# A change to a kernel

A Trainium2 kernel in Tile for eight cores. Each change is traced through the code before it is run; then its result is given, and at the end why.

## The inputs

From the reference program:

~~~python
kernel_name = 'mk_decoder_postln_d1_seqx_r4_3c0ffb'
~~~

The reference program's inputs, by name, type and shape, before any split over the cores:

~~~text
x: bfloat16 [16, 512, 256]
ctx_512: bfloat16 [16, 64, 128]
L0_attn_pre_norm_w: bfloat16 [256]
L0_attn_in_proj_w: bfloat16 [768, 256]
L0_attn_short_w: bfloat16 [768, 1, 3]
L0_attn_short_b: bfloat16 [768]
L0_attn_log_poles: bfloat16 [256, 16, 1]
L0_attn_residues: bfloat16 [256, 16]
L0_attn_D_skip: bfloat16 [256]
L0_attn_out_proj_w: bfloat16 [256, 256]
L0_attn_post_norm_w: bfloat16 [256]
L0_attn_l1_w: bfloat16 [672, 256]
L0_attn_l2_w: bfloat16 [672, 256]
L0_attn_l3_w: bfloat16 [256, 672]
L0_xattn_Wk: bfloat16 [256, 256]
L0_xattn_bk: bfloat16 [256]
L0_xattn_Wq: bfloat16 [256, 256]
L0_xattn_bq: bfloat16 [256]
L0_xattn_Wv: bfloat16 [256, 256]
L0_xattn_bv: bfloat16 [256]
L0_xattn_Wck: bfloat16 [128, 256]
L0_xattn_bck: bfloat16 [256]
L0_xattn_Wcq: bfloat16 [256, 256]
L0_xattn_bcq: bfloat16 [256]
L0_xattn_Wcv: bfloat16 [128, 256]
L0_xattn_bcv: bfloat16 [256]
L0_xattn_Wp: bfloat16 [256, 256]
L0_xattn_bp: bfloat16 [256]
L0_ffn_U1: bfloat16 [256, 64]
L0_ffn_V1: bfloat16 [64, 1024]
L0_ffn_b1: bfloat16 [1024]
L0_ffn_U2: bfloat16 [1024, 64]
L0_ffn_V2: bfloat16 [64, 256]
L0_ffn_b2: bfloat16 [256]
~~~

## The kernel

This version passes the check below.

~~~python
from contextlib import ExitStack
import concourse.bass as bass
import concourse.tile as tile
from concourse import mybir
from concourse.libnrt import (
    PhysicalAddress,
    get_dma_mask_from_physical,
    logical_to_physical_core_id,
)
BF = mybir.dt.bfloat16
F32 = mybir.dt.float32
I32 = mybir.dt.int32
ACTF = mybir.ActivationFunctionType
ALU = mybir.AluOpType
AX = mybir.AxisListType
POOL = mybir.EngineType.Pool
def input_shard_spec():
    ax = ("core_a", "core_b", "hbm")
    return {"x": (ax, None, None), "ctx_512": (ax, None, None)}
class Kern:
    def __init__(self, tc, ins, outs):
        self.tc, self.nc, self.ins, self.outs = tc, tc.nc, ins, outs
        self.ev = 0
    def order(self, cur, prev):
        if prev is not None:
            self.tc.add_manual_dep(
                cur.ins,
                prev.ins.name,
                mybir.DependencyInfo(mybir.DependencyClass.NoSync, mybir.DependencyReason.DATA),
                reason="psum bank group order",
            )
    def mm(self, chain, out, lhsT, rhs, start, stop, **kw):
        i = self.nc.tensor.matmul(out, lhsT=lhsT, rhs=rhs, start=start, stop=stop, **kw)
        self.order(i, chain[0])
        chain[0] = i
        return i
    def tr(self, chain, out, in_, ident):
        i = self.nc.tensor.transpose(out, in_, ident)
        self.order(i, chain[0])
        chain[0] = i
        return i
    def evict(self, out, in_, scale=None):
        nc = self.nc
        self.ev += 1
        if self.ev % 2:
            if scale is None:
                nc.vector.tensor_copy(out, in_)
            else:
                nc.vector.tensor_scalar(out, in_, scale, None, op0=ALU.mult)
        else:
            if scale is None:
                nc.scalar.copy(out, in_)
            else:
                nc.scalar.activation(out, in_, ACTF.Copy, scale=scale)
def kernel(tc, ins, outs):
    nc = tc.nc
    K = Kern(tc, ins, outs)
    order, mm, tr, evict = K.order, K.mm, K.tr, K.evict
    out = outs[0]
    V, A, P = nc.vector, nc.scalar, nc.gpsimd
    L = "L0_attn_"
    X = "L0_xattn_"
    Fp = "L0_ffn_"
    with ExitStack() as es:
        cst = es.enter_context(tc.tile_pool(name="cst", bufs=1))
        wk = es.enter_context(tc.tile_pool(name="wk", bufs=2))
        dram = es.enter_context(tc.tile_pool(name="dram", bufs=1, space=bass.MemoryType.DRAM))
        ps = es.enter_context(tc.tile_pool(name="ps", bufs=4, space=bass.MemoryType.PSUM))
        def C(shape, dt, name):
            return cst.tile(shape, dt, name=name)
        es1 = ExitStack()
        p1 = es1.enter_context(tc.tile_pool(name="p1", bufs=1))
        def C1(shape, dt, name, tag=None):
            return p1.tile(shape, dt, name=name, tag=tag or name)
        ident = C([128, 128], BF, "ident")
        P.memset(ident[:], 1.0)
        P.affine_select(out=ident[:], in_=ident[:], pattern=[[-1, 128]], compare_op=ALU.is_equal,
                        fill=0.0, base=0, channel_multiplier=1)
        pio = C([128, 1], I32, "pio")
        P.iota(pio[:], pattern=[[0, 1]], base=0, channel_multiplier=1)
        taui = C([128, 33], I32, "taui")
        P.iota(taui[:], pattern=[[1, 33]], base=0, channel_multiplier=0)
        nhalf = C([128, 8], F32, "nhalf")
        P.memset(nhalf[:], -0.5)
        zt = C1([32, 256], BF, "zt")
        P.memset(zt[:], 0.0)
        Tm = C1([128, 4, 32, 64], BF, "Tm")
        Bm = C1([128, 2, 32, 128], BF, "Bm")
        Cm = C1([128, 32, 4, 32], BF, "Cm")
        V.memset(Cm[:].rearrange("p b c e -> p (b c e)").bitcast(F32), 0.0)
        P.memset(Bm[:].rearrange("p a b c -> p (a b c)").bitcast(F32), 0.0)
        xs = [C([128, 4, 256], BF, f"x{b}") for b in range(2)]
        def load_x(b):
            nc.sync.dma_start(out=xs[b][:], in_=ins["x"][b].rearrange("(j p) c -> p j c", p=128))
        load_x(0)
        win = C1([128, 6, 256], BF, "win")
        nc.scalar.dma_start(out=win[:], in_=ins[L + "in_proj_w"].rearrange("(m p) c -> p m c", p=128))
        load_x(1)
        swr = C1([6, 384], BF, "swr")
        nc.sync.dma_start(out=swr[:], in_=ins[L + "short_w"].rearrange("(m p) o k -> m (p o k)", p=128))
        vrA = C1([8, 128], BF, "vrA")
        nc.sync.dma_start(out=vrA[0:6, :], in_=ins[L + "short_b"].rearrange("(m p) -> m p", p=128))
        nc.sync.dma_start(out=vrA[6:8, :], in_=ins[L + "pre_norm_w"].rearrange("(m p) -> m p", p=128))
        lp = C([128, 2, 16], BF, "lp")
        nc.sync.dma_start(out=lp[:], in_=ins[L + "log_poles"].rearrange("(h p) s o -> p h (s o)", p=128))
        rs = C([128, 2, 16], BF, "rs")
        nc.sync.dma_start(out=rs[:], in_=ins[L + "residues"].rearrange("(h p) s -> p h s", p=128))
        lpB = C1([128, 2, 512], BF, "lpB")
        lpv = ins[L + "log_poles"].rearrange("(h q d) s o -> q h (d s o)", q=4, d=32)
        rB = C1([128, 2, 512], BF, "rB")
        rv = ins[L + "residues"].rearrange("(h q d) s -> q h (d s)", q=4, d=32)
        for q in range(4):
            nc.sync.dma_start(out=lpB[32 * q : 32 * q + 32], in_=lpv[q].unsqueeze(0).broadcast_to([32, 2, 512]))
        for q in range(4):
            nc.sync.dma_start(out=rB[32 * q : 32 * q + 32], in_=rv[q].unsqueeze(0).broadcast_to([32, 2, 512]))
        vrB = C1([24, 128], BF, "vrB")
        rows = [(0, 2, L + "post_norm_w"), (2, 2, L + "D_skip"), (4, 2, X + "bq"), (6, 2, X + "bk"), (8, 2, X + "bcq"),
                (10, 2, X + "bck"), (12, 8, Fp + "b1"), (20, 2, X + "bv"), (22, 2, X + "bcv")]
        for i, (o, n, name) in enumerate(rows):
            nc.sync.dma_start(out=vrB[o : o + n, :], in_=ins[name].rearrange("(m p) -> m p", p=128))
        wout = C1([128, 2, 256], BF, "wout")
        nc.sync.dma_start(out=wout[:], in_=ins[L + "out_proj_w"].rearrange("(m p) c -> p m c", p=128))
        w12 = []
        for i, n in enumerate(("l1_w", "l2_w")):
            t = C1([112, 6, 256], BF, n)
            nc.sync.dma_start(out=t[:], in_=ins[L + n].rearrange("(m p) c -> p m c", p=112))
            w12.append(t)
        w3 = C1([128, 2, 672], BF, "w3")
        nc.sync.dma_start(out=w3[:], in_=ins[L + "l3_w"].rearrange("(m p) f -> p m f", p=128))
        W = {}
        for n in ("Wq", "Wk", "Wv", "Wcq", "Wp"):
            t = C([128, 2, 256], BF, n)
            nc.sync.dma_start(out=t[:], in_=ins[X + n].rearrange("(k p) c -> p k c", p=128))
            W[n] = t
        for n in ("Wck", "Wcv"):
            t = C([128, 256], BF, n)
            nc.sync.dma_start(out=t[:], in_=ins[X + n][:, :])
            W[n] = t
        ctx = C([128, 128], BF, "ctx")
        nc.sync.dma_start(out=ctx[:], in_=ins["ctx_512"].rearrange("b t c -> (b t) c"))
        U1 = C([128, 2, 64], BF, "U1")
        nc.sync.dma_start(out=U1[:], in_=ins[Fp + "U1"].rearrange("(k p) r -> p k r", p=128))
        V1 = C([64, 1024], BF, "V1")
        nc.sync.dma_start(out=V1[:], in_=ins[Fp + "V1"][:, :])
        U2 = C([128, 8, 64], BF, "U2")
        nc.sync.dma_start(out=U2[:], in_=ins[Fp + "U2"].rearrange("(k p) r -> p k r", p=128))
        V2 = C([64, 256], BF, "V2")
        nc.sync.dma_start(out=V2[:], in_=ins[Fp + "V2"][:, :])
        bpB = C([128, 256], BF, "bpB")
        nc.sync.dma_start(out=bpB[:], in_=ins[X + "bp"].rearrange("(o c) -> o c", o=1).broadcast_to([128, 256]))
        b2B = C([128, 256], BF, "b2B")
        nc.sync.dma_start(out=b2B[:], in_=ins[Fp + "b2"].rearrange("(o c) -> o c", o=1).broadcast_to([128, 256]))
        pti = C([128, 3], I32, "pti")
        V.tensor_scalar(pti[:, 0:1], pio[:], 31, None, op0=ALU.bitwise_and)
        V.tensor_scalar(pti[:, 1:2], pio[:], 4, 1, op0=ALU.logical_shift_right, op1=ALU.bitwise_and)
        V.tensor_scalar(pti[:, 2:3], pio[:], 4, 7, op0=ALU.logical_shift_right, op1=ALU.bitwise_and)
        ptf = C([128, 3], F32, "ptf")
        V.tensor_copy(ptf[:], pti[:])
        t31 = C([128, 1], F32, "t31")
        V.tensor_scalar(t31[:], ptf[:, 0:1], -1.0, 31.0, op0=ALU.mult, op1=ALU.add)
        hm = C([128, 2], F32, "hm")
        V.tensor_scalar(hm[:, 0:1], ptf[:, 1:2], -1.0, 1.0, op0=ALU.mult, op1=ALU.add)
        V.tensor_copy(hm[:, 1:2], ptf[:, 1:2])
        hmask = C([128, 8], F32, "hmask")
        for i in range(8):
            V.tensor_scalar(hmask[:, i : i + 1], ptf[:, 2:3], float(i), None, op0=ALU.is_equal)
        tau = C([128, 33], F32, "tau")
        V.tensor_scalar(tau[:], taui[:], -1.0, 32.0, op0=ALU.mult, op1=ALU.add)
        def rsqrt(dst, src, mul, eps, n):
            t = wk.tile([128, 4], F32, tag="rsq", name="rsq", bufs=4)
            V.tensor_scalar(t[:, :n], src, mul, eps, op0=ALU.mult, op1=ALU.add)
            P.tensor_tensor(dst, t[:, :n], nhalf[:, :n], op=ALU.pow)
        ptv = ps.tile([128, 26], BF, tag="mm", name="ptv")
        ch = [None]
        for k in range(3):
            tr(ch, ptv[:, 6 * k : 6 * k + 6], swr[:].rearrange("m (p k) -> m k p", k=3)[:, k, :], ident[0:6, 0:6])
        tr(ch, ptv[:, 18:26], vrA[:], ident[0:8, 0:8])
        vA = C([128, 26], F32, "vA")
        V.tensor_copy(vA[:], ptv[:])
        prew = vA[:, 24:26]
        def sw(k, m):
            return vA[:, 6 * k + m : 6 * k + m + 1]
        def sb(m):
            return vA[:, 18 + m : 19 + m]
        xnT = C1([128, 2, 2, 514], BF, "xnT")
        V.memset(xnT[:, :, :, 0:2], 0.0)
        for b in range(2):
            rstd = wk.tile([128, 4], F32, tag="rstd", name="rstd")
            ss = wk.tile([128, 4], F32, tag="ss", name="ss")
            junk = wk.tile([128, 256], BF, tag="junk", name="junk")
            for j in range(4):
                if j < 2:
                    A.activation(junk[:], xs[b][:, j, :], ACTF.Square, accum_out=ss[:, j : j + 1])
                else:
                    st = wk.tile([128, 6], F32, tag="st", name="st", bufs=4)
                    mv = wk.tile([128, 2], F32, tag="mv1", name="mv", bufs=4)
                    V.bn_stats(st[:], xs[b][:, j, :])
                    V.bn_aggr(mv[:], st[:])
                    m2 = wk.tile([128, 1], F32, tag="m2", name="m2", bufs=4)
                    V.tensor_tensor(m2[:], mv[:, 0:1], mv[:, 0:1], op=ALU.mult)
                    V.tensor_scalar(ss[:, j : j + 1], m2[:], mv[:, 1:2], 256.0, op0=ALU.add, op1=ALU.mult)
            rsqrt(rstd[:], ss[:], 1.0 / 256, 1e-6, 4)
            xn = wk.tile([128, 4, 256], BF, tag="xn", name="xn")
            for j in range(4):
                xlast = V.tensor_scalar(xn[:, j, :], xs[b][:, j, :], rstd[:, j : j + 1], None, op0=ALU.mult)
            pt = ps.tile([128, 2, 512], BF, tag="mm", name="pt")
            ch = [None]
            for k in range(2):
                for j in range(4):
                    tr(ch, pt[:, k, 128 * j : 128 * j + 128], xn[:, j, 128 * k : 128 * k + 128], ident[:])
            for k in range(2):
                evict(xnT[:, k, b, 2:514], pt[:, k, :])
        diag = C1([128, 2, 3, 128], BF, "diag")
        inT3 = C1([128, 2, 2, 384], BF, "inT3")
        for m in range(2):
            for k in range(3):
                V.tensor_scalar(diag[:, m, k, :], ident[:], sw(k, 4 + m), None, op0=ALU.mult)
            for k in range(2):
                pt = ps.tile([128, 384], F32, tag="mm", name="ptw")
                mm([None], pt[:], win[:, 4 + m, 128 * k : 128 * k + 128], diag[:, m].rearrange("p a b -> p (a b)"), True, True)
                evict(inT3[:, k, m, :], pt[:], scale=prew[:, k : k + 1])
        inT = C1([128, 2, 512], BF, "inT")
        for k in range(2):
            pt = ps.tile([128, 512], BF, tag="mm", name="ptw")
            ch = [None]
            for m in range(4):
                tr(ch, pt[:, 128 * m : 128 * m + 128], win[:, m, 128 * k : 128 * k + 128], ident[:])
            evict(inT[:, k, :], pt[:], scale=prew[:, k : k + 1])
        ptb = ps.tile([128, 24], BF, tag="mm", name="ptb")
        tr([None], ptb[:], vrB[:], ident[0:24, 0:24])
        vB = C([128, 24], F32, "vB")
        V.tensor_copy(vB[:], ptb[:])
        postw = vB[:, 0:2]
        P.memset(Tm[:].rearrange("p a b c -> p (a b c)").bitcast(F32), 0.0)
        lpf = C1([128, 2, 16], F32, "lpf")
        V.tensor_copy(lpf[:], lp[:])
        rsf = C1([128, 2, 16], F32, "rsf")
        V.tensor_copy(rsf[:], rs[:])
        E1 = C1([128, 2, 32, 16], F32, "E1")
        for h in range(2):
            P.tensor_tensor(E1[:, h], lpf[:, h, :].unsqueeze(1).broadcast_to([128, 32, 16]),
                            tau[:, 1:33].unsqueeze(2).broadcast_to([128, 32, 16]), op=ALU.mult)
        A.activation(E1[:], E1[:], ACTF.Exp)
        hh = C1([128, 2, 32], F32, "hh")
        for h in range(2):
            i = V.tensor_tensor(E1[:, h], E1[:, h], rsf[:, h, :].unsqueeze(1).broadcast_to([128, 32, 16]), op=ALU.mult)
            order(i, xlast)
            V.tensor_reduce(hh[:, h, :], E1[:, h], axis=AX.X, op=ALU.add)
        V.tensor_tensor(hh[:, :, 31], hh[:, :, 31], vB[:, 2:4], op=ALU.add)
        hb = C1([128, 64], BF, "hb")
        V.tensor_copy(hb[:], hh[:].rearrange("p a b -> p (a b)"))
        hT = C1([128, 64], BF, "hT")
        V.transpose(hT[:], hb[:])
        HP = dram.tile([4, 64, 64], BF, name="HP")
        nc.scalar.dma_start(out=HP[:, 32:64, :].rearrange("q a b -> a q b"), in_=zt[:].rearrange("a (q b) -> a q b", q=4))
        for q in range(4):
            (nc.sync, nc.scalar)[q % 2].dma_start(out=HP[q, 0:32, :], in_=hT[32 * q : 32 * q + 32, :])
        hp0 = HP[:]
        for q in range(4):
            src = bass.AP(tensor=hp0.tensor, offset=hp0.offset + q * 4096, ap=[[64, 32], [1, 2048]])
            (nc.sync, nc.scalar)[q % 2].dma_start(out=Tm[32 * q : 32 * q + 32, q, :, :].rearrange("p a b -> p (a b)"), in_=src)
        Bd = C1([128, 2, 32, 16], BF, "Bd")
        Bdf = Bd[:].rearrange("p a b c -> p (a b c)")
        A.activation(Bdf, lpB[:].rearrange("p a b -> p (a b)"), ACTF.Exp, scale=t31[:, 0:1])
        V.tensor_tensor(Bdf, Bdf, rB[:].rearrange("p a b -> p (a b)"), op=ALU.mult)
        for q in range(4):
            for h in range(2):
                P.tensor_copy(Bm[32 * q : 32 * q + 32, h, :, 32 * q + 16 * h : 32 * q + 16 * h + 16],
                              Bd[32 * q : 32 * q + 32, h])
        lp2 = C([128, 32], F32, "lp2")
        V.transpose(lp2[:], lpf[:].rearrange("p a b -> p (a b)"))
        EC = C1([128, 32, 32], F32, "EC")
        P.tensor_tensor(EC[:], lp2[:].unsqueeze(2).broadcast_to([128, 32, 32]),
                        tau[:, 0:32].unsqueeze(1).broadcast_to([128, 32, 32]), op=ALU.mult)
        Cd = C1([128, 32, 32], BF, "Cd")
        A.activation(Cd[:], EC[:], ACTF.Exp)
        for q in range(4):
            (V, P)[q % 2].tensor_copy(Cm[32 * q : 32 * q + 32, :, q, :], Cd[32 * q : 32 * q + 32])
        pd = C([128, 32], F32, "pd")
        A.activation(pd[:], lp2[:], ACTF.Exp, scale=32.0)
        dec = C1([128, 32, 2, 16], F32, "dec")
        P.tensor_copy(dec[:].rearrange("p d b c -> p d (b c)"), pd[:].unsqueeze(2).broadcast_to([128, 32, 32]))
        P.memset(dec[:, :, :, 0], 0.0)
        x2s = C1([128, 2, 2, 512], BF, "x2s")
        U = C1([128, 2, 32, 2, 16], BF, "U")
        def proj1(m, b):
            pz = ps.tile([128, 512], F32, tag="mm", name="pz")
            ch = [None]
            for k in range(2):
                mm(ch, pz[:], inT[:, k, 128 * m : 128 * m + 128], xnT[:, k, b, 2:514], k == 0, k == 1)
            return pz
        for b in range(2):
            for h in range(2):
                pz = ps.tile([128, 512], F32, tag="mm", name="pz")
                ch = [None]
                for k in range(2):
                    for t in range(3):
                        mm(ch, pz[:], inT3[:, k, h, 128 * t : 128 * t + 128], xnT[:, k, b, t : t + 512],
                           k == 0 and t == 0, k == 1 and t == 2)
                v = wk.tile([128, 512], BF, tag="v", name="v")
                A.activation(v[:], pz[:], ACTF.Identity, bias=sb(4 + h))
                m = 2 + h
                pz = proj1(m, b)
                a = wk.tile([128, 512], BF, tag="xv", name="a")
                A.activation(a[:], pz[:], ACTF.Identity, scale=sw(2, m), bias=sb(m))
                for k in (1, 0):
                    s = 2 - k
                    V.scalar_tensor_tensor(a[:, s:512], pz[:, 0 : 512 - s], sw(k, m), a[:, s:512], op0=ALU.mult, op1=ALU.add)
                V.tensor_tensor(a[:], a[:], v[:], op=ALU.mult)
                V.transpose(U[:, h, :, b, :].rearrange("p d c -> p c d"), a[:].rearrange("p (c t) -> p c t", t=32))
        for b in range(2):
            for h in range(2):
                pz = proj1(h, b)
                t2 = x2s[:, h, b, :]
                A.activation(t2, pz[:], ACTF.Identity, scale=sw(2, h), bias=sb(h))
                for k in (1, 0):
                    s = 2 - k
                    tk = wk.tile([128, 512], BF, tag="tk", name="tk", bufs=4)
                    A.activation(tk[:], pz[:], ACTF.Copy, scale=sw(k, h))
                    P.tensor_tensor(t2[:, s:512], t2[:, s:512], tk[:, 0 : 512 - s], op=ALU.add)
        SB = C1([128, 32, 2, 16], BF, "SB")
        SBm = [C1([128, 32, 2, 16], BF, f"SBm{h}") for h in range(2)]
        for d0 in range(2):
            pS = ps.tile([128, 16, 32], F32, tag="mm", name="pS")
            ch = [None]
            for d in range(16):
                for h in range(2):
                    mm(ch, pS[:, d, :], Bm[:, h, 16 * d0 + d, :],
                       U[:, h, 16 * d0 + d].rearrange("p b c -> p (b c)"), h == 0, h == 1)
            dsl = slice(16 * d0, 16 * d0 + 16)
            V.tensor_tensor_scan(SB[:, dsl].rearrange("p d b c -> p (d b c)"),
                                 dec[:, dsl].rearrange("p d b c -> p (d b c)"),
                                 pS[:].rearrange("p d n -> p (d n)"), 0.0, op0=ALU.mult, op1=ALU.add)
            for h in range(2):
                V.tensor_scalar(SBm[h][:, dsl], SB[:, dsl], hm[:, h : h + 1], None, op0=ALU.mult)
        yT = C([128, 2, 2, 512], BF, "yT")
        for h in range(2):
            pY = ps.tile([128, 32, 2, 16], F32, tag="big", name="pY", bufs=2)
            ch = [None]
            for d in range(32):
                mm(ch, pY[:, d].rearrange("p b c -> p (b c)"), Tm[:].rearrange("p q t g -> p (q t) g")[:, :, h * 32 + d],
                   U[:, h, d].rearrange("p b c -> p (b c)"), d % 16 == 0, False, skip_group_check=True)
            for d in range(32):
                mm(ch, pY[:, d, :, 1:16], Cm[:, d].rearrange("p q t -> p (q t)"), SBm[h][:, d, :, 0:15],
                   False, True, skip_group_check=True)
            for b in range(2):
                yc = wk.tile([128, 512], F32, tag="yc", name="yc")
                V.transpose(yc[:].rearrange("p (c t) -> p c t", t=32), pY[:, :, b, :].rearrange("p d c -> p c d"))
                (V, P)[b].tensor_tensor(yT[:, h, b, :].rearrange("p (c t) -> p c t", t=32), yc[:].rearrange("p (c t) -> p c t", t=32)[:, :, ::-1],
                                x2s[:, h, b, :].rearrange("p (c t) -> p c t", t=32), op=ALU.mult)
        outT = C([128, 2, 256], BF, "outT")
        pt = ps.tile([128, 2, 256], BF, tag="mm", name="ptw")
        ch = [None]
        for m in range(2):
            for k in range(2):
                tr(ch, pt[:, k, 128 * m : 128 * m + 128], wout[:, m, 128 * k : 128 * k + 128], ident[:])
        evict(outT[:], pt[:])
        lT = []
        for i in range(2):
            t = C([128, 2, 672], BF, f"lT{i}")
            for k in range(2):
                pt = ps.tile([128, 672], BF, tag="mm", name="ptw")
                ch = [None]
                for m in range(6):
                    tr(ch, pt[:, 112 * m : 112 * m + 112], w12[i][:, m, 128 * k : 128 * k + 128], ident[0:112, 0:112])
                evict(t[:, k, :], pt[:], scale=postw[:, k : k + 1])
            lT.append(t)
        l3T = C([112, 6, 256], BF, "l3T")
        for f0 in range(2):
            pt = ps.tile([112, 3, 256], BF, tag="mm", name="ptw")
            ch = [None]
            for f in range(3):
                for m in range(2):
                    tr(ch, pt[:, f, 128 * m : 128 * m + 128],
                       w3[:, m, 112 * (3 * f0 + f) : 112 * (3 * f0 + f) + 112], ident[:])
            evict(l3T[:, 3 * f0 : 3 * f0 + 3, :], pt[:])
        es1.close()
        at = es.enter_context(tc.tile_pool(name="at", bufs=2, reuse_waits="tile"))
        fin = C([128, 2, 4, 256], BF, "fin")
        every = C([128, 8, 2, 4, 256], BF, "every")
        Vaug = C([128, 2, 4, 16, 17], BF, "Vaug")
        P.memset(Vaug[:, :, :, :, 16:17], 1.0)
        ctxT = C([128, 2, 2, 64], BF, "ctxT")
        kcm = C([128, 2, 2, 4, 2, 64], BF, "kcm")
        Vc = C([128, 2, 8, 34], BF, "Vc")
        row0 = C([128, 256], BF, "row0")
        def cross_kv():
            pt = ps.tile([128, 128], BF, tag="mm", name="ptw")
            tr([None], pt[:], ctx[:], ident[:])
            for r in range(2):
                evict(ctxT[:, :, r, :], pt[:].rearrange("p (b t) -> p b t", b=2))
            for g in range(2):
                pk = ps.tile([128, 2, 64], F32, tag="mm", name="pk")
                mm([None], pk[:].rearrange("p b t -> p (b t)"), W["Wck"][:, 128 * g : 128 * g + 128],
                   ctxT[:, :, 0, :], True, True)
                kf = wk.tile([128, 2, 64], BF, tag="kf", name="kf")
                V.tensor_scalar(kf[:], pk[:], vB[:, 10 + g : 11 + g], None, op0=ALU.add)
                for i in range(8):
                    V.tensor_scalar(kcm[:, :, g, i // 2, i % 2, :], kf[:], hmask[:, i : i + 1], None, op0=ALU.mult)
            P.memset(Vc[:], 0.0)
            P.memset(Vc[0:64, :, :, 16:17], 1.0)
            P.memset(Vc[64:128, :, :, 33:34], 1.0)
            for b in range(2):
                pv = ps.tile([128, 8, 2, 16], F32, tag="mm", name="pvc")
                mm([None], pv[:].rearrange("p a e d -> p (a e d)"), ctxT[:, b].rearrange("p r t -> p (r t)"),
                   W["Wcv"][:], True, True)
                V.tensor_copy(Vc[0:64, b, :, 0:16], pv[0:64, :, 0, :])
                A.copy(Vc[64:128, b, :, 17:33], pv[64:128, :, 1, :])
            bvs = C([128, 2], F32, "bvs")
            V.tensor_tensor(bvs[:], vB[:, 20:22], vB[:, 22:24], op=ALU.add)
            bvr = C([128, 2, 128], BF, "bvr")
            V.tensor_copy(bvr[:], bvs[:].unsqueeze(2).broadcast_to([128, 2, 128]))
            pb = ps.tile([128, 256], F32, tag="mm", name="pb")
            ch = [None]
            for k in range(2):
                mm(ch, pb[:], bvr[:, k, :], W["Wp"][:, k, :], k == 0, k == 1)
            V.tensor_tensor(row0[:], pb[:], bpB[:], op=ALU.add)
        def layer_norm(pr, dst):
            mv = wk.tile([128, 2, 2], F32, tag="mv", name="mv", bufs=4)
            for i in range(2):
                st = wk.tile([128, 6], F32, tag="st", name="st", bufs=4)
                V.bn_stats(st[:], pr[:, i, :])
                V.bn_aggr(mv[:, i, :], st[:])
            rstd = wk.tile([128, 2], F32, tag="lrstd", name="lrstd", bufs=4)
            rsqrt(rstd[:], mv[:, :, 1], 1.0, 1e-5, 2)
            for i in range(2):
                V.tensor_scalar(dst[:, i, :], pr[:, i, :], mv[:, i, 0:1], rstd[:, i : i + 1],
                                op0=ALU.subtract, op1=ALU.mult)
        def transposed(src, name):
            t = at.tile([128, 2, 512], BF, tag="aT", name=name, bufs=2)
            pt = ps.tile([128, 2, 512], BF, tag="mm", name="pt")
            ch = [None]
            for k in range(2):
                for j in range(4):
                    tr(ch, pt[:, k, 128 * j : 128 * j + 128], src[:, j, 128 * k : 128 * k + 128], ident[:])
            evict(t[:, 0, :], pt[:, 0, :])
            evict(t[:, 1, :], pt[:, 1, :])
            return t
        x1s = []
        achain = [None]
        def actf(*args, **kw):
            i = A.activation(*args, **kw)
            order(i, achain[0])
            achain[0] = i
        def mlp_stage(b):
            y = at.tile([128, 4, 256], BF, tag="y", name="y")
            sxy = at.tile([128, 4, 256], BF, tag="sxy", name="sxy")
            ss = wk.tile([128, 4], F32, tag="ss", name="ss")
            for jp in range(2):
                po = ps.tile([128, 2, 256], F32, tag="mm", name="po")
                ch = [None]
                for i in range(2):
                    j = 2 * jp + i
                    for k in range(2):
                        mm(ch, po[:, i, :], yT[:, k, b, 128 * j : 128 * j + 128], outT[:, k, :], k == 0, False)
                    mm(ch, po[:, i, :], ident[:], xs[b][:, j, :], False, True)
                junk = wk.tile([128, 256], BF, tag="junk", name="junk")
                for i in range(2):
                    A.activation(junk[:], po[:, i, :], ACTF.Square, accum_out=ss[:, 2 * jp + i : 2 * jp + i + 1])
                V.tensor_copy(y[:, 2 * jp : 2 * jp + 2, :], po[:])
                P.tensor_tensor(sxy[:, 2 * jp : 2 * jp + 2, :], y[:, 2 * jp : 2 * jp + 2, :], xs[b][:, 2 * jp : 2 * jp + 2, :], op=ALU.add)
            rstd = wk.tile([128, 4], F32, tag="rstd", name="rstd")
            rsqrt(rstd[:], ss[:], 1.0 / 256, 1e-6, 4)
            zm = wk.tile([128, 4, 256], BF, tag="xn", name="zm")
            for j in range(4):
                V.tensor_scalar(zm[:, j, :], y[:, j, :], rstd[:, j : j + 1], None, op0=ALU.mult)
            zT = transposed(zm, "zT")
            yield
            gm = at.tile([112, 6, 512], BF, tag="gm", name="gm", bufs=1)
            for f in range(6):
                p12 = []
                for i in range(2):
                    pl = ps.tile([112, 512], F32, tag="mm", name="pl")
                    ch = [None]
                    for k in range(2):
                        mm(ch, pl[:], lT[i][:, k, 112 * f : 112 * f + 112], zT[:, k, :], k == 0, k == 1)
                    p12.append(pl)
                ge = at.tile([112, 512], BF, tag="ge", name="ge")
                actf(ge[:], p12[0][:], ACTF.Gelu_apprx_tanh)
                V.tensor_tensor(gm[:, f, :], p12[1][:], ge[:], op=ALU.mult)
            yield
            x1 = C([128, 4, 256], BF, f"x1_{b}")
            x1r = C([128, 4, 256], BF, f"x1r_{b}")
            for jp in range(2):
                pr = ps.tile([128, 2, 256], F32, tag="mm", name="pr")
                ch = [None]
                for i in range(2):
                    j = 2 * jp + i
                    for f in range(6):
                        mm(ch, pr[:, i, :], gm[:, f, 128 * j : 128 * j + 128], l3T[:, f, :], f == 0, False)
                    mm(ch, pr[:, i, :], ident[:], sxy[:, j, :], False, True)
                layer_norm(pr, x1[:, 2 * jp : 2 * jp + 2, :])
                P.tensor_tensor(x1r[:, 2 * jp : 2 * jp + 2, :], x1[:, 2 * jp : 2 * jp + 2, :],
                                row0[:].unsqueeze(1).broadcast_to([128, 2, 256]), op=ALU.add)
            x1s.append((x1, x1r))
            yield
        def attn_stage(b):
            x1 = x1s[b][0]
            xT = transposed(x1, "x1T")
            qT = at.tile([128, 2, 512], BF, tag="qT", name="qT")
            cqT = at.tile([128, 2, 512], BF, tag="cqT", name="cqT")
            km = [at.tile([128, 8, 512], BF, tag="km", name="km", bufs=3) for _ in range(2)]
            for g in range(2):
                for nm, dst, bo in (("Wq", qT, 4), ("Wcq", cqT, 8)):
                    pq = ps.tile([128, 512], F32, tag="mm", name="pq")
                    ch = [None]
                    for k in range(2):
                        mm(ch, pq[:], W[nm][:, k, 128 * g : 128 * g + 128], xT[:, k, :], k == 0, k == 1)
                    V.tensor_scalar(dst[:, g, :], pq[:], vB[:, bo + g : bo + g + 1], None, op0=ALU.add)
                pq = ps.tile([128, 512], F32, tag="mm", name="pq")
                ch = [None]
                for k in range(2):
                    mm(ch, pq[:], W["Wk"][:, k, 128 * g : 128 * g + 128], xT[:, k, :], k == 0, k == 1)
                kk = at.tile([128, 512], BF, tag="kk", name="kk")
                V.tensor_scalar(kk[:], pq[:], vB[:, 6 + g : 7 + g], None, op0=ALU.add)
                for i in range(8):
                    V.tensor_scalar(km[g][:, i, :], kk[:], hmask[:, i : i + 1], None, op0=ALU.mult)
            for jp in range(2):
                pv = ps.tile([128, 2, 256], F32, tag="mm", name="pvv")
                ch = [None]
                for i in range(2):
                    j = 2 * jp + i
                    for k in range(2):
                        mm(ch, pv[:, i, :], xT[:, k, 128 * j : 128 * j + 128], W["Wv"][:, k, :], k == 0, k == 1)
                V.tensor_copy(Vaug[:, b, 2 * jp : 2 * jp + 2, :, 0:16],
                              pv[:].rearrange("p i (h d) -> p i h d", d=16))
            ys = at.tile([128, 4, 16, 16], BF, tag="ys", name="ys")
            yc = at.tile([128, 4, 16, 16], BF, tag="ycr", name="ycr")
            yield
            def normalise(po, dst, hq):
                R = wk.tile([128, 4, 4], F32, tag="R", name="R", bufs=4)
                V.reciprocal(R[:], po[:, :, :, 16])
                V.tensor_tensor(dst[:, :, 4 * hq : 4 * hq + 4, :], po[:, :, :, 0:16],
                                R[:].unsqueeze(3).broadcast_to([128, 4, 4, 16]), op=ALU.mult)
            pts = {}
            pos = {}
            def exp_unit(hq, pieces, key):
                S = ps.tile([128, 1024], F32, tag="big", name="S", bufs=2)
                ch = [None]
                for (h, kt, off, n) in pieces:
                    mm(ch, S[:, off : off + n], km[hq // 2][:, h % 8, 128 * kt : 128 * kt + 128],
                       qT[:, hq // 2, 128 * kt : 512], True, True)
                PT = at.tile([128, 1024], BF, tag="PT", name="PT", bufs=8)
                actf(PT[:], S[:], ACTF.Exp, scale=0.25)
                for (h, kt, off, n) in pieces:
                    pts[h, kt] = (PT, off)
                if key == "B":
                    for o in (0, 512):
                        v = PT[:, o : o + 512].rearrange("p (a t) -> p a t", t=128)[:, 0:4:3, :]
                        P.affine_select(out=v, in_=v, pattern=[[0, 2], [1, 128]],
                                        compare_op=ALU.is_ge, fill=0.0, base=0, channel_multiplier=-1)
                else:
                    n = 2 if key == "A" else 4
                    v = PT[:].rearrange("p (a t) -> p a t", a=n)[:, :, 0:128]
                    P.affine_select(out=v, in_=v, pattern=[[0, n], [1, 128]],
                                    compare_op=ALU.is_ge, fill=0.0, base=0, channel_multiplier=-1)
            def unit_a(hq, p):
                h0, h1 = 4 * hq + 2 * p, 4 * hq + 2 * p + 1
                exp_unit(hq, [(h0, 0, 0, 512), (h1, 0, 512, 512)], "A")
            def unit_b(hq, p):
                h0, h1 = 4 * hq + 2 * p, 4 * hq + 2 * p + 1
                exp_unit(hq, [(h0, 1, 0, 384), (h0, 3, 384, 128), (h1, 1, 512, 384), (h1, 3, 896, 128)], "B")
            def unit_c(hq):
                exp_unit(hq, [(4 * hq + i, 2, 256 * i, 256) for i in range(4)], "C")
            def unit_x(hq):
                S = ps.tile([128, 1024], F32, tag="big", name="S", bufs=2)
                ch = [None]
                for p in range(2):
                    j = (2 * hq + p) % 4
                    mm(ch, S[:, 512 * p : 512 * p + 512], kcm[:, b, hq // 2, j].rearrange("p e t -> p (e t)"),
                       cqT[:, hq // 2, :], True, True)
                PT = at.tile([128, 1024], BF, tag="PT", name="PT", bufs=8)
                actf(PT[:], S[:], ACTF.Exp, scale=0.25)
                pts["x", hq] = PT
            def pv_pair(hq, p):
                if p == 0:
                    pos[hq] = (ps.tile([128, 4, 4, 17], F32, tag="mm", name="po"), [None])
                po, ch = pos[hq]
                for i in (2 * p, 2 * p + 1):
                    h = 4 * hq + i
                    for qt in range(4):
                        for kt in range(qt + 1):
                            PT, off = pts[h, kt]
                            o = off + 128 * (qt - kt)
                            mm(ch, po[:, qt, i, :], PT[:, o : o + 128], Vaug[:, b, kt, h, :], kt == 0, kt == qt)
                if p == 1:
                    normalise(po, ys, hq)
            def pv_x(hq):
                PT = pts["x", hq]
                po = ps.tile([128, 4, 4, 17], F32, tag="mm", name="po")
                ch = [None]
                for p in range(2):
                    for qt in range(4):
                        mm(ch, po[:, qt, 2 * p : 2 * p + 2, :], PT[:, 512 * p + 128 * qt : 512 * p + 128 * qt + 128],
                           Vc[:, b, 2 * hq + p, :], True, True)
                normalise(po, yc, hq)
            for hq in range(4):
                unit_c(hq)
                if hq:
                    pv_pair(hq - 1, 1)
                unit_a(hq, 0)
                if hq:
                    pv_x(hq - 1)
                unit_b(hq, 0)
                yield
                unit_a(hq, 1)
                pv_pair(hq, 0)
                unit_b(hq, 1)
                unit_x(hq)
                yield
            pv_pair(3, 1)
            pv_x(3)
            yield
            yaT = at.tile([128, 2, 512], BF, tag="aT", name="yaT", bufs=2)
            for g in range(2):
                pt = ps.tile([128, 512], F32, tag="mm", name="pya")
                ch = [None]
                for qt in range(4):
                    for i, s in enumerate((ys, yc)):
                        mm(ch, pt[:, 128 * qt : 128 * qt + 128],
                           s[:, qt, 8 * g : 8 * g + 8, :].rearrange("p h d -> p (h d)"), ident[:], i == 0, i == 1)
                evict(yaT[:, g, :], pt[:])
            yield yaT
        def tail_stage(b, yaT):
            x1r = x1s[b][1]
            x2r = at.tile([128, 4, 256], BF, tag="x2r", name="x2r")
            x2 = at.tile([128, 4, 256], BF, tag="x2", name="x2")
            for jp in range(2):
                pr = ps.tile([128, 2, 256], F32, tag="mm", name="pr")
                ch = [None]
                for i in range(2):
                    j = 2 * jp + i
                    for k in range(2):
                        mm(ch, pr[:, i, :], yaT[:, k, 128 * j : 128 * j + 128], W["Wp"][:, k, :], k == 0, False)
                    mm(ch, pr[:, i, :], ident[:], x1r[:, j, :], False, True)
                layer_norm(pr, x2[:, 2 * jp : 2 * jp + 2, :])
                P.tensor_tensor(x2r[:, 2 * jp : 2 * jp + 2, :], x2[:, 2 * jp : 2 * jp + 2, :],
                                b2B[:].unsqueeze(1).broadcast_to([128, 2, 256]), op=ALU.add)
            xT = transposed(x2, "x2T")
            pp = ps.tile([64, 512], F32, tag="mm", name="pp")
            ch = [None]
            for k in range(2):
                mm(ch, pp[:], U1[:, k, :], xT[:, k, :], k == 0, k == 1)
            pT = wk.tile([64, 512], BF, tag="pT", name="pT")
            evict(pT[:], pp[:])
            ht = at.tile([128, 8, 512], BF, tag="ht", name="ht", bufs=1)
            for f in range(8):
                ph = ps.tile([128, 512], F32, tag="mm", name="ph")
                mm([None], ph[:], V1[:, 128 * f : 128 * f + 128], pT[:], True, True)
                actf(ht[:, f, :], ph[:], ACTF.Gelu_apprx_tanh, bias=vB[:, 12 + f : 13 + f])
            pq = ps.tile([64, 512], F32, tag="mm", name="pqq")
            ch = [None]
            for f in range(8):
                mm(ch, pq[:], U2[:, f, :], ht[:, f, :], f == 0, f == 7)
            qT = wk.tile([64, 512], BF, tag="qq", name="qq")
            evict(qT[:], pq[:])
            for jp in range(2):
                pr = ps.tile([128, 2, 256], F32, tag="mm", name="pr")
                ch = [None]
                for i in range(2):
                    j = 2 * jp + i
                    mm(ch, pr[:, i, :], qT[:, 128 * j : 128 * j + 128], V2[:], True, False)
                    mm(ch, pr[:, i, :], ident[:], x2r[:, j, :], False, True)
                layer_norm(pr, fin[:, b, 2 * jp : 2 * jp + 2, :])
        def exchange(b, cc):
            recv = cc.sems[b]
            for arm in tc.SwitchCoreId([POOL], n=128):
                rank = arm.logical % 8
                dst = logical_to_physical_core_id(arm.logical - rank, arm.node_id_4, trn_type="TRN2")
                pa = PhysicalAddress.from_phys(dst)
                mask = get_dma_mask_from_physical(int(arm) % 128, dst)
                cc.remote_dma(every[:, rank, b].rearrange("p j c -> p (j c)"),
                              fin[:, b].rearrange("p j c -> p (j c)"),
                              remote_sem=recv, pid=pa.pnc, routing_id=pa.rid, dma_engine_mask=mask)
                if rank == 0:
                    cc.wait_inc(recv, 4 * 16 + 4 * 8, acquire=[every[:, :, b]])
            ov = out.rearrange("(r b) (j p) c -> b r p j c", r=8, b=2, p=128)
            for r in range(8):
                nc.sync.dma_start(out=ov[b, r], in_=every[:, r, b])
        def run(g, n):
            r = None
            for _ in range(n):
                r = next(g)
            return r
        m0, m1 = mlp_stage(0), mlp_stage(1)
        run(m0, 1)
        run(m1, 1)
        cross_kv()
        run(m0, 2)
        run(m1, 1)
        a0, a1 = attn_stage(0), attn_stage(1)
        run(a0, 1)
        run(m1, 1)
        run(a0, 2)
        for r in range(8):
            P.memset(every[:, r].rearrange("p b j c -> p (b j c)").bitcast(F32), 0.0)
        run(a0, 4)
        run(a1, 1)
        run(a0, 3)
        run(a1, 3)
        ya0 = run(a0, 1)
        tail_stage(0, ya0)
        run(a1, 6)
        ya1 = run(a1, 1)
        with tc.collective(replica_groups=[list(range(8))], shared_outs=[every[:]], sems=2) as cc:
            exchange(0, cc)
            tail_stage(1, ya1)
            exchange(1, cc)
~~~

## The check

Each version is built for the chip and then run in the instruction-level simulator with its race detector on. The run must end, and the outputs must be finite and agree with the reference within bounds. A version can fail by a data race, a semaphore race, a deadlock, NaN or inf, wrong values, a read of memory that it has not written, or a refusal by the build. The simulator fills memory that was never written with NaN and refuses most reads of bytes that still belong to an earlier tile. Tile gives a tile its slot at its first write; tiles of one tag take their slots in the order in which the code first writes them, while other ready work may be reordered; a deadlock over slots is found when the kernel is built.

## Change 1, to the kernel above

~~~diff
--- before.py
+++ after.py
@@ -169,7 +169,7 @@
         def rsqrt(dst, src, mul, eps, n):
             t = wk.tile([128, 4], F32, tag="rsq", name="rsq", bufs=4)
             V.tensor_scalar(t[:, :n], src, mul, eps, op0=ALU.mult, op1=ALU.add)
-            P.tensor_tensor(dst, t[:, :n], nhalf[:, :n], op=ALU.pow)
+            return P.tensor_tensor(dst, t[:, :n], nhalf[:, :n], op=ALU.pow)
         ptv = ps.tile([128, 26], BF, tag="mm", name="ptv")
         ch = [None]
         for k in range(3):
@@ -231,15 +231,15 @@
         vB = C([128, 24], F32, "vB")
         V.tensor_copy(vB[:], ptb[:])
         postw = vB[:, 0:2]
-        P.memset(Tm[:].rearrange("p a b c -> p (a b c)").bitcast(F32), 0.0)
         lpf = C1([128, 2, 16], F32, "lpf")
         V.tensor_copy(lpf[:], lp[:])
         rsf = C1([128, 2, 16], F32, "rsf")
         V.tensor_copy(rsf[:], rs[:])
         E1 = C1([128, 2, 32, 16], F32, "E1")
         for h in range(2):
-            P.tensor_tensor(E1[:, h], lpf[:, h, :].unsqueeze(1).broadcast_to([128, 32, 16]),
-                            tau[:, 1:33].unsqueeze(2).broadcast_to([128, 32, 16]), op=ALU.mult)
+            plast = P.tensor_tensor(E1[:, h], lpf[:, h, :].unsqueeze(1).broadcast_to([128, 32, 16]),
+                                    tau[:, 1:33].unsqueeze(2).broadcast_to([128, 32, 16]), op=ALU.mult)
+        order(P.memset(Tm[:].rearrange("p a b c -> p (a b c)").bitcast(F32), 0.0), plast)
         A.activation(E1[:], E1[:], ACTF.Exp)
         hh = C1([128, 2, 32], F32, "hh")
         for h in range(2):
@@ -346,7 +346,7 @@
             for b in range(2):
                 yc = wk.tile([128, 512], F32, tag="yc", name="yc")
                 V.transpose(yc[:].rearrange("p (c t) -> p c t", t=32), pY[:, :, b, :].rearrange("p d c -> p c d"))
-                (V, P)[b].tensor_tensor(yT[:, h, b, :].rearrange("p (c t) -> p c t", t=32), yc[:].rearrange("p (c t) -> p c t", t=32)[:, :, ::-1],
+                ylast = (V, P)[b].tensor_tensor(yT[:, h, b, :].rearrange("p (c t) -> p c t", t=32), yc[:].rearrange("p (c t) -> p c t", t=32)[:, :, ::-1],
                                 x2s[:, h, b, :].rearrange("p (c t) -> p c t", t=32), op=ALU.mult)
         outT = C([128, 2, 256], BF, "outT")
         pt = ps.tile([128, 2, 256], BF, tag="mm", name="ptw")
@@ -396,7 +396,7 @@
                 kf = wk.tile([128, 2, 64], BF, tag="kf", name="kf")
                 V.tensor_scalar(kf[:], pk[:], vB[:, 10 + g : 11 + g], None, op0=ALU.add)
                 for i in range(8):
-                    V.tensor_scalar(kcm[:, :, g, i // 2, i % 2, :], kf[:], hmask[:, i : i + 1], None, op0=ALU.mult)
+                    P.tensor_scalar(kcm[:, :, g, i // 2, i % 2, :], kf[:], hmask[:, i : i + 1], None, op0=ALU.mult)
             P.memset(Vc[:], 0.0)
             P.memset(Vc[0:64, :, :, 16:17], 1.0)
             P.memset(Vc[64:128, :, :, 33:34], 1.0)
@@ -415,7 +415,7 @@
             for k in range(2):
                 mm(ch, pb[:], bvr[:, k, :], W["Wp"][:, k, :], k == 0, k == 1)
             V.tensor_tensor(row0[:], pb[:], bpB[:], op=ALU.add)
-        def layer_norm(pr, dst):
+        def layer_norm(pr, dst, act=False):
             mv = wk.tile([128, 2, 2], F32, tag="mv", name="mv", bufs=4)
             for i in range(2):
                 st = wk.tile([128, 6], F32, tag="st", name="st", bufs=4)
@@ -423,7 +423,11 @@
                 V.bn_aggr(mv[:, i, :], st[:])
             rstd = wk.tile([128, 2], F32, tag="lrstd", name="lrstd", bufs=4)
             rsqrt(rstd[:], mv[:, :, 1], 1.0, 1e-5, 2)
-            for i in range(2):
+            if act:
+                nm = wk.tile([128, 1], F32, tag="nm", name="nm", bufs=4)
+                V.tensor_scalar(nm[:], mv[:, 1, 0:1], rstd[:, 1:2], -1.0, op0=ALU.mult, op1=ALU.mult)
+                A.activation(dst[:, 1, :], pr[:, 1, :], ACTF.Identity, scale=rstd[:, 1:2], bias=nm[:])
+            for i in range(1 if act else 2):
                 V.tensor_scalar(dst[:, i, :], pr[:, i, :], mv[:, i, 0:1], rstd[:, i : i + 1],
                                 op0=ALU.subtract, op1=ALU.mult)
         def transposed(src, name):
@@ -458,9 +462,11 @@
                 for i in range(2):
                     A.activation(junk[:], po[:, i, :], ACTF.Square, accum_out=ss[:, 2 * jp + i : 2 * jp + i + 1])
                 V.tensor_copy(y[:, 2 * jp : 2 * jp + 2, :], po[:])
-                P.tensor_tensor(sxy[:, 2 * jp : 2 * jp + 2, :], y[:, 2 * jp : 2 * jp + 2, :], xs[b][:, 2 * jp : 2 * jp + 2, :], op=ALU.add)
             rstd = wk.tile([128, 4], F32, tag="rstd", name="rstd")
-            rsqrt(rstd[:], ss[:], 1.0 / 256, 1e-6, 4)
+            rlast = rsqrt(rstd[:], ss[:], 1.0 / 256, 1e-6, 4)
+            for jp in range(2):
+                sl = slice(2 * jp, 2 * jp + 2)
+                order(P.tensor_tensor(sxy[:, sl, :], y[:, sl, :], xs[b][:, sl, :], op=ALU.add), rlast)
             zm = wk.tile([128, 4, 256], BF, tag="xn", name="zm")
             for j in range(4):
                 V.tensor_scalar(zm[:, j, :], y[:, j, :], rstd[:, j : j + 1], None, op0=ALU.mult)
@@ -489,7 +495,7 @@
                     for f in range(6):
                         mm(ch, pr[:, i, :], gm[:, f, 128 * j : 128 * j + 128], l3T[:, f, :], f == 0, False)
                     mm(ch, pr[:, i, :], ident[:], sxy[:, j, :], False, True)
-                layer_norm(pr, x1[:, 2 * jp : 2 * jp + 2, :])
+                layer_norm(pr, x1[:, 2 * jp : 2 * jp + 2, :], act=True)
                 P.tensor_tensor(x1r[:, 2 * jp : 2 * jp + 2, :], x1[:, 2 * jp : 2 * jp + 2, :],
                                 row0[:].unsqueeze(1).broadcast_to([128, 2, 256]), op=ALU.add)
             x1s.append((x1, x1r))
@@ -636,6 +642,7 @@
                 layer_norm(pr, x2[:, 2 * jp : 2 * jp + 2, :])
                 P.tensor_tensor(x2r[:, 2 * jp : 2 * jp + 2, :], x2[:, 2 * jp : 2 * jp + 2, :],
                                 b2B[:].unsqueeze(1).broadcast_to([128, 2, 256]), op=ALU.add)
+            yield
             xT = transposed(x2, "x2T")
             pp = ps.tile([64, 512], F32, tag="mm", name="pp")
             ch = [None]
@@ -643,11 +650,13 @@
                 mm(ch, pp[:], U1[:, k, :], xT[:, k, :], k == 0, k == 1)
             pT = wk.tile([64, 512], BF, tag="pT", name="pT")
             evict(pT[:], pp[:])
+            yield
             ht = at.tile([128, 8, 512], BF, tag="ht", name="ht", bufs=1)
             for f in range(8):
                 ph = ps.tile([128, 512], F32, tag="mm", name="ph")
                 mm([None], ph[:], V1[:, 128 * f : 128 * f + 128], pT[:], True, True)
                 actf(ht[:, f, :], ph[:], ACTF.Gelu_apprx_tanh, bias=vB[:, 12 + f : 13 + f])
+            yield
             pq = ps.tile([64, 512], F32, tag="mm", name="pqq")
             ch = [None]
             for f in range(8):
@@ -662,6 +671,7 @@
                     mm(ch, pr[:, i, :], qT[:, 128 * j : 128 * j + 128], V2[:], True, False)
                     mm(ch, pr[:, i, :], ident[:], x2r[:, j, :], False, True)
                 layer_norm(pr, fin[:, b, 2 * jp : 2 * jp + 2, :])
+            yield
         def exchange(b, cc):
             recv = cc.sems[b]
             for arm in tc.SwitchCoreId([POOL], n=128):
@@ -685,24 +695,33 @@
         m0, m1 = mlp_stage(0), mlp_stage(1)
         run(m0, 1)
         run(m1, 1)
+        run(m0, 2)
         cross_kv()
-        run(m0, 2)
         run(m1, 1)
         a0, a1 = attn_stage(0), attn_stage(1)
         run(a0, 1)
         run(m1, 1)
         run(a0, 2)
         for r in range(8):
-            P.memset(every[:, r].rearrange("p b j c -> p (b j c)").bitcast(F32), 0.0)
+            order(P.memset(every[:, r].rearrange("p b j c -> p (b j c)").bitcast(F32), 0.0), ylast)
         run(a0, 4)
         run(a1, 1)
-        run(a0, 3)
+        run(a0, 2)
+        run(a1, 1)
+        run(a0, 1)
+        ya0 = run(a0, 1)
+        run(a1, 1)
+        t0, t1 = tail_stage(0, ya0), None
+        run(t0, 1)
+        run(a1, 2)
+        run(t0, 1)
+        run(a1, 1)
+        run(t0, 1)
+        run(a1, 1)
+        run(t0, 1)
         run(a1, 3)
-        ya0 = run(a0, 1)
-        tail_stage(0, ya0)
-        run(a1, 6)
         ya1 = run(a1, 1)
         with tc.collective(replica_groups=[list(range(8))], shared_outs=[every[:]], sems=2) as cc:
             exchange(0, cc)
-            tail_stage(1, ya1)
+            run(tail_stage(1, ya1), 4)
             exchange(1, cc)
~~~

### Trace

1. The diff, in order.
- `rsqrt` returns its Pool instruction.
- `P.memset(Tm...)` moves after the two E1 products and is ordered behind `plast`.
- `ylast` names the yT multiply.
- `kcm` masking moves from Vector to Pool.
- `layer_norm` gains `act`, with tag "nm" (bufs 4) and a ScalarE normalise of row 1.
- The `sxy` adds move behind `rlast`.
- `mlp_stage` calls `layer_norm(..., act=True)`.
- `tail_stage` gains four yields.
- The driver moves `run(m0, 2)` ahead of `cross_kv()`, orders the `every` memsets behind `ylast`, and interleaves a0, a1 and t0.

2. `rsqrt` return and `rlast`. The callers in `layer_norm` and the x norm ignore the value. `rlast` is the Pool pow writing `rstd`; the `sxy` adds are later Pool instructions reading `y` and `xs[b]`. `y[:, 2*jp...]` is written by `V.tensor_copy(y...)` for both jp before them. `sxy` is read only by the third segment's `ident` matmul, traced later. The edge points backward in the trace, so it makes no cycle.

3. Tm memset. Is Tm still zeroed before its DMA blocks arrive? The memset is traced before `dma_start(out=Tm[32 * q : 32 * q + 32, q, :, :]...)`, so those writes come after it as write-after-write on the same tile. `plast` is h=1's E1 product, which reads `lpf` and `tau`, neither depending on Tm. Closed.

4. `kcm` on Pool. Can the operands be reached? `kf` is a BF16 SBUF tile, `hmask` is fp32 SBUF and `kcm` is SBUF; the PSUM tile `pk` is still read by Vector. The Trainium skill's GPSIMD page rules out PSUM for that engine, and none appears here. `kcm[:, :, g, i // 2, i % 2, :]` covers i=0 (0,0), i=3 (1,1) and i=7 (3,1), so all eight slots are written as before.

5. `layer_norm(act=True)`. `nm` is `mv[:, 1, 0:1] * rstd[:, 1:2] * -1`, of shape [128,1]. The activation gives `pr*rstd - mean*rstd`, the old result for row 1. `mv[:, 1, :]` and `rstd` are written earlier. ScalarE may read PSUM, and the ScalarE page gives `func(scale * in + bias)` with [128,1] operands for both. The loop `range(1)` leaves i=0 on Vector. Is there a same-bank read by two engines on `pr`? Both touch one bank, and the Tile layer serialises two engines on a bank of one tensor. Closed.

6. Generator counts. `mlp_stage` yields after `zT`, after the `gm` loop and after `x1s.append`: three. m0 gets 1+2 and m1 gets 1+1+1. `attn_stage` yields 1 + 8 + 1 + 1 = 11. a0 gets 1+2+4+2+1+1 = 11, with the eleventh assigned to `ya0`. a1 gets 1+1+1+2+1+1+3+1 = 11, with the last assigned to `ya1`. `tail_stage` yields four; t0 gets 4, and the call inside the collective runs 4. No body is cut short, and the last `layer_norm(pr, fin...)` is traced before `exchange(1, cc)`.

7. What moved ahead of what in the driver? The old order was `run(m0, 1)`, `run(m1, 1)`, `cross_kv()`, `run(m0, 2)`. The new order is `run(m0, 1)`, `run(m1, 1)`, `run(m0, 2)`, `cross_kv()`. `run(m0, 2)` traces m0 from its first yield to its third, so it covers both the `gm` segment and the `x1` segment. Does either read something `cross_kv` writes?
- Of the `cst` tiles, `cross_kv` writes `ctxT`, `kcm`, `Vc`, `bvs`, `bvr` and `row0`.
- The `gm` segment reads `lT`, `zT` and its own tiles, none of them in that list.
- The third segment reads `gm`, `l3T`, `ident`, `sxy`, and in its Pool add: `row0[:].unsqueeze(1).broadcast_to([128, 2, 256])`.

8. Who writes `row0` before that read? It is declared as `row0 = C([128, 256], BF, "row0")`, a tile call with no data. Its only writer is `V.tensor_tensor(row0[:], pb[:], bpB[:], op=ALU.add)`, inside `cross_kv`. No memset or DMA names it. At m0's third segment, jp=0, the add into `x1r[:, 0:2, :]` reads all 256 columns of `row0` with no earlier write in the trace. jp=1 repeats this for `x1r[:, 2:4, :]`.

9. Could dependency tracking still place the `cross_kv` write first? Dependencies come from the access history in program order: the later write to `row0` becomes a write-after-read behind the two adds, not a producer for them. No `order(...)` edge links them, and one from the write to the adds would oppose that. The slot is given at first write, so at the read the tile has not even been given bytes by a write. m1's third segment is `run(m1, 1)` after `run(a0, 1)`, following `cross_kv()`, so b=1 is sound; b=0 is not.

10. Is the stale result consumed? `x1s.append((x1, x1r))` hands it to `tail_stage(0, ya0)`, where `mm(ch, pr[:, i, :], ident[:], x1r[:, j, :], False, True)` feeds it to the norm and `fin`. Unwritten memory holds NaN, so any run that went on would carry NaN to the output; the read itself is met earlier.

11. Other places, briefly. `every` memsets behind `ylast`: the last assignment is h=1, b=1, on Pool, far earlier in the trace, and it does not read `every`; closed. Tag "aT" (bufs 2) sees zT0, zT1, x1T0, x1T1, yaT0, x2T0, yaT1, x2T1. x2T0 reuses x1T1's slot, whose readers are in a1's first segment; yaT1 reuses yaT0's, read by t0's first segment. Both are traced earlier. Tag "mm" has four slots, and a1 holds one `po` open across a yield, leaving three for t0. For "PT" (bufs 8), a0's hq=3 leaves C, A1, B1 and x live when a1 allocates three: seven. No cycle appears.

12. Weighing. The rescheduled tail and attention pieces balance, and the engine moves are legal. The read of `row0` in m0's third segment precedes its only write on every schedule that keeps the traced order. It is an unwritten-memory read, ahead of any NaN in an output. The forecast is a failure by reading memory that was never written.

Verdict before the run: it reads memory that it has not written, or goes out of bounds (chance of passing: 3 in 100).

### Result

The version read memory that it had not written, or went out of bounds.

~~~text
concourse.bass_interp.WorkerFailure: Worker process crashed during simulation: 1 (exit code 1), 2 (exit code 1), 3 (exit code 1), 4 (exit code 1), 5 (exit code 1), 6 (exit code 1), 7 (exit code 1), 8 (exit code 1)
Worker 1 raised RuntimeError: Attempt to read data for sbuf tensor row0_795 (id: 124) accessed memory that's uninitialized
(The other workers' errors are in this exception's `raised`, and on stderr.)
~~~

## Trying a fix

Step 8 found this fault: the message's sbuf tensor row0_795 (id: 124), raised in worker 1, is `row0`, read by m0's third segment before `cross_kv()` writes it. The repair advances m0 only through its `gm` segment first; m1 already follows `cross_kv()`.

~~~diff
--- before.py
+++ after.py
@@ -696,6 +696,7 @@
         run(m0, 1)
         run(m1, 1)
-        run(m0, 2)
+        run(m0, 1)
         cross_kv()
+        run(m0, 1)
         run(m1, 1)
         a0, a1 = attn_stage(0), attn_stage(1)
~~~

The write to `row0` now precedes both of m0's Pool adds, while the `gm` segment stays ahead of `cross_kv()` as the change intended. m0 still advances three times in all, and `gm`, with its single slot, is read before m1 writes its own. No tile or byte is added. The remaining risk is a fault that the early stop hid, in the interleaved tail or the collective; the counts in the trace speak against one. Chance of passing: 89 in 100.

The patched version passed the check.

The pass confirms the repair in the simulator; the patched version was not run on a chip. The patch cures the fault, because `row0` is now written before m0's Pool adds read it. It gives up one part of the change: m0's `x1` segment no longer stands ahead of `cross_kv()`. Computing `row0` in a helper of its own, called before that segment, would be another place to mend, which no run tested.

## Why change 1 failed

Dependencies follow program order: in straight code like this, outside a `For_i` loop, a tile must be written in the traced order before a read that is to get its value, since a write that is traced later waits for the read and never feeds it. The code and the message bear the rule out. Before the change, `cross_kv()` stood before `run(m0, 2)`. A chip would be harmed too: by the code's order it would add whatever those SBUF bytes held into `x1r` for b=0, and so into the output. No chip run is shown.

The trace in hindsight. The forecast was right, by the real cause. Steps 7 and 8 decided it, and both hold. The pass of the patched version settles, for the simulator, the points examined in steps 3 to 6 and 11: the Tm memset, `kcm` on Pool, the ScalarE normalise, the generator counts and the slot rotation. The failing run had not settled the values, since it stopped at the read of `row0`.

To carry over. When generator stages are moved past a helper that fills shared tiles, list every tile the helper writes and check each segment now traced before it for a read of one of them.
